# A change to a kernel

A Trainium2 kernel in raw Bass. Each change is traced through the code before it is run; then its result is given, and at the end why.

## The inputs

The reference program's inputs, by name, type and shape:

~~~text
L0_attn_x: float32 [8, 256, 256]
L0_attn_Wq: float32 [256, 2048]
L0_attn_Wk: float32 [256, 512]
L0_attn_Wv: float32 [256, 512]
L0_attn_Wo: float32 [2048, 256]
L0_attn_gq: float32 [128]
L0_attn_gk: float32 [128]
L0_ffn_gate_w: float32 [8, 256]
L0_ffn_w1: float32 [8, 176, 256]
L0_ffn_w2: float32 [8, 256, 176]
L0_ffn_w3: float32 [8, 176, 256]
L0_ffn_sw1: float32 [176, 256]
L0_ffn_sw2: float32 [256, 176]
L0_ffn_sw3: float32 [176, 256]
L0_ffn_expert_bias: float32 [8]
L0_c: float32 [8, 256]
L0_wmod: float32 [256, 1536]
L1_attn_w_q: float32 [128, 256]
L1_attn_w_k: float32 [128, 256]
L1_attn_w_v: float32 [128, 256]
L1_attn_w_o: float32 [256, 128]
L1_attn_gate: float32 [1]
L1_attn_M: float32 [128, 128]
L1_attn_z: float32 [128]
L1_ffn_norm_w: float32 [256]
L1_ffn_gate_w: float32 [16, 256]
L1_ffn_gate_b: float32 [16]
L1_ffn_w1: float32 [16, 512, 256]
L1_ffn_b1: float32 [16, 512]
L1_ffn_w2: float32 [16, 256, 256]
L1_ffn_b2: float32 [16, 256]
L1_c: float32 [8, 256]
L1_wmod: float32 [256, 1536]
~~~

## The kernel

This version passes the check below. Parts that the changes do not touch are left out, as marked.

~~~python
import numpy as np
import concourse.bass as bass
from concourse import mybir
from contextlib import ExitStack
ALU = mybir.AluOpType
ACT = mybir.ActivationFunctionType
AXX = mybir.AxisListType.X
F32 = mybir.dt.float32
BF16 = mybir.dt.bfloat16
U32 = mybir.dt.uint32
I32 = mybir.dt.int32
# ... lines 12 to 18 stand in the diff
    stage: name
    for name, stages in {
        "kv_on_pe": "k_mm v_mm k_t", "kv_on_dve": "k_var k_n k_out", "kv_on_act": "k_sq v_out",
        "rsqrt_on_pool": "ln_rs k_rs q_rs f_rs", "norm_on_dve": "ln_var ln_x",
        "mod_on_pe": "mod_mm modc_mm", "mod_on_dve": "silu mod_out mod_clamp mod_one modc_out",
        "route_on_pe": "f_t f_gate f_rank s_mm s_t", "route_on_act": "f_sq f_src f_ht f_hb f_gb f_sig f_exp s_tanh s_at",
# ... lines 25 to 31 stand in the diff
        "lin_on_pe": "qk_mm vv_mm ls_mm num o1_t wo1", "lin_on_dve": "el_min el_out ls_mask den o1", "lin_on_act": "el_exp vv_out o1_out",
        "res_on_dve": "res",
# ... lines 34 to 36 left out
ENGINE = {
    stage: (engine, float(weight))
    for engine, stages in {
        "PE": "n_mm .25 n_pre .2 n_sel .95 x_t .25 h_mm 1.8 y_mm .95 g_t .25 g_mm .95 h_t .45 k_mm 1.72 v_mm 1.72 k_t .45 mod_mm 1.72 modc_mm 3.6 f_t .45 f_gate .9 f_rank .4 s_mm 1.2 s_t .22 d_mm .3 d_t .5 d_y 2.7 "
              "p_t .33 scores .78 q_mm 1.73 q_ss .9 pv .65 wo .87 qk_mm 1.73 vv_mm .87 ls_mm .65 num .56 o1_t .22 wo1 .87",
        "ACT": "w_in 1.95 x_out .38 e_tanh .43 g_out .4 h_mod 1.05 k_sq 1.6 v_out .6 f_ht .62 f_hb .62 f_sig .2 f_sq .9 f_src .9 f_gb .6 f_exp .7 s_tanh .3 s_at .38 d_tanh .32 d_at .95 "
# ... lines 43 to 54 stand in the diff
        self.eng, self.passed = eng, {}
    def wait_ge(self, sem, value):
        if self.passed.get(sem.name, 0) < value:
            self.passed[sem.name] = value
            self.eng.wait_ge(sem, value)
class Chain:
    def __init__(self, sem):
        self.sem, self.n = sem, 0
    def up(self):
        self.n += 1
        return 1
class Plan:
# ... lines 67 to 69 left out
        self.free, self.held = list(POOLED), {}
        self.end.update({("in", load): t for load, t in LANDED.items()})
    def add(self, stage, *key, slot=0, by=1, bank=None, first=False, last=False):
        k = (stage, *key)
        sem = SIGNAL.get(stage, stage), slot
        n = self.count[sem] = self.count.get(sem, 0) + by
# ... lines 76 to 83 left out
    def chain(self, late, steps):
        self.chains.append([late, steps, next(steps), 0.0])
    def begin(self, c):
        late, steps, ask, ready = c
# ... lines 88 to 107 left out
    def run(self, until=None):
        while self.chains and (until is None or until not in self.end):
            best = None
            for c in self.chains:
                t, bank = self.begin(c)
                late = c[2].get("late", c[0])
# ... lines 114 to 138 left out
                self.chains.remove(c)
def do(stage, *key, **how):
    return {"do": (stage, *key), **how}
def lay_out():
    p = Plan()
    KV, LATE, EARLY, UNIT, FILL = 0.0, 0.0, 0.1, 0.1, 1.0
    def norm(k, b, *after):
        yield do("ln_var", k, b, after=after)
        yield do("ln_rs", k, b)
    def to_h(l, b, *after):
        yield from norm(2 * l, b, *after)
        yield do("ln_x", 2 * l, b, after=[("h_t", l, b - 1)] * (b > 0) + [("res", 1, b - 1)] * (l == 1 and b > 0))
# ... lines 151 to 176 left out
    def start_h():
        yield from to_h(0, 0, ("in", "x0"))
        for t in range(2):
            p.chain(KV, keys(0, t))
# ... lines 181 to 194 stand in the diff
            yield do("mod_out", l, n, bank=bk, last=True, after=[("mod_store", 0)] * l)
        for i in range(2):
            yield do("mod_clamp", l, i)
        yield do("mod_one", l)
        yield do("mod_store", l, slot=l, by=16)
# ... lines 200 to 208 stand in the diff
            yield from mod_rows(1)
    def queries():
# ... lines 211 to 237 left out
    def ffn0(b):
        prev = b > 0
# ... lines 240 to 258 left out
    def shared(b, i):
        bk = yield do("s_mm", b, i, first=True, after=[("f_ht", 0, b), ("in", "sw")] + [("s_x", b - 1, i)] * (b > 0))
        yield do("s_tanh", b, i, bank=bk)
        yield do("s_act", b, i, bank=bk, last=True)
        bk = yield do("s_t", b, i, first=True)
        yield do("s_at", b, i, bank=bk, last=True)
# ... lines 265 to 272 stand in the diff
        for e in range(r, 8, 2):
            room = [("d_t", b, 0, e // 4)] if i else [("d_t", b - 1, 1, e // 4)] * (b > 0)
# ... lines 275 to 281 left out
    def lin_attn(b):
# ... lines 283 to 300 left out
        f0 = yield do("wo1", b, first=True, after=[("bc", 1, b)])
        yield do("res", 1, b, bank=f0, last=True)
        p.chain(LATE, ffn1(b))
# ... lines 304 to 310 stand in the diff
        yield do("f_var", b)
        yield do("f_rs", b)
        yield do("f_src", b, after=[("f_send", 1, b - 1, 1, 3), ("f_t", 1, b - 1), ("g_t", b - 1)] * prev)
        yield do("f_gb", b, aside=True)
# ... lines 315 to 323 left out
        if b in (PART - 1, NB - 1):
            p.chain(LATE, spread(b // (NB - 1)))
        yield do("f_w", 1, b)
        p.chain(LATE, offsets(b))
# ... lines 328 to 334 stand in the diff
        bk = yield do("g_mm", b, first=True)
        yield do("g_add", b, bank=bk, last=True)
        yield do("f_gain", b, after=[("f_send", 1, b, 1, 3)] * (b == NB - 1))
        if b + 2 < NB:
            yield do("bc", 1, b + 2, slot=4 + b % 2, by=16, aside=True, after=[("f_gb", b)])
        yield do("f_x", b)
        yield do("store", b, by=16)
# ... lines 342 to 356 stand in the diff
        after = [("n_bi", 0), ("res", 0, NB - 1), ("store", PART - 1), ("f_send", 1, PART - 1, 1, 3)] + [("y_out", n - RINGS[0])] * (n >= RINGS[0])
        yield do("xb", n, slot=n % RINGS[0], by=16, after=after)
        if n + 1 < FIRST:
            p.chain(FILL, block(n + 1))
        yield do("x_t", n, bank=1, first=True, late=0.0, after=[("x_out", n - 1)] * (n > 0))
# ... lines 362 to 368 left out
        yield do("y_mm", n, bank=4 + n % 2, first=True, after=[("w2x", n)] + [("y_mm", n - 1)] * (n > 0))
        yield do("y_out", n, bank=4 + n % 2, last=True, after=[("y_add", n - 3)] * (n >= 3))
        yield do("y_add", n, slot=n % 2, by=16, after=[("y_add", n - 2)] * (n >= 2))
    def clamp(n):
        yield do("e_b", n, bank=2 + n % 2, last=True, after=[("e_a", n)] + [("y_mm", n - 3)] * (n >= 3))
    def weights_in():
        for n in range(FIRST):
            yield do("w_in", n, aside=True, after=[("w12",), ("n_bi", 0)] + [("h_mm", n - 2)] * (n >= 2))
    def weights_out():
        for n in range(FIRST):
            yield do("w2x", n, slot=n % 4, by=16, aside=True, after=[("n_bi", 0), ("res", 0, NB - 1)] + [("y_mm", n - 4)] * (n >= 4))
    def load_block(n):
        p.add("xb", n, slot=RINGS[0] + (n - FIRST) % RINGS[1], by=16)
    p.chain(KV, start_h())
    p.chain(KV, start())
    p.chain(LATE, fill())
# ... lines 385 to 423 left out
def build(nc, I, out):
    with ExitStack() as ctx:
# ... lines 426 to 433 left out
        own = {e: ctx.enter_context(nc.semaphore(f"{e}_own")) for e in ("dve", "act")}
        def done(stage, *key):
            slot, n = plan.value[(stage, *key)]
            return sems[slot], n
        def mine(stage, *key):
            return sems[plan.value[(stage, *key)][0]]
        bank = [ctx.enter_context(nc.psum_tensor(f"bank{i}", [128, 512], F32)) for i in range(8)]
# ... lines 441 to 447 stand in the diff
        BC = sb("BC", [128, 6, 1024])
        SC = sb("SC", [128, 10392])
# ... lines 450 to 458 left out
        def sc(a, n):
            return SC[:, a:a + n]
# ... lines 461 to 477 left out
        xnA = pair(RB[:, 4480:4992])
        resA = pair(RB[:, 4992:5504])
# ... lines 480 to 486 stand in the diff
        XB = (X[:, 0:12, :].rearrange("p t n -> p (t n)")[:, 0:530 * RINGS[0]].rearrange("p (r n) -> p r n", r=RINGS[0]),
              RC[:, 0:530 * RINGS[1]].rearrange("p (r n) -> p r n", r=RINGS[1]))
        F0, LA, F1 = 0, 5108, 7798
        hhT2 = tuple(sc(a, 512).rearrange("p (t c n) -> p t c n", t=2, c=2) for a in (F0, F1))
        xn2 = tuple(pair(sc(a + 512, 512)) for a in (F0, F1))
# ... lines 492 to 497 left out
        dact = sc(F0 + 3360, 704).bitcast(BF16).rearrange("p (h e n) -> p h e n", h=2, e=4)
        dactT = SC[0:88, F0 + 4064:F0 + 5088].bitcast(BF16).rearrange("p (h e c n) -> p h e c n", h=2, e=4, c=2)
        nw_ = free[:, 0:400], sc(F1, 400)
        h1, s1T, xnL = pair(sc(LA, 512)), pair(sc(LA + 1024, 512)), pair(sc(LA + 2178, 512))
        e1 = sc(LA + 512, 512)
# ... lines 503 to 509 stand in the diff
        mask1 = sb("mask1", [128, 384], BF16)
        onesf = sb("onesf", [128, 1])
# ... lines 512 to 551 left out
        zi = sb("zi", [1, 16], I32)
        bi = sb("bi", [1, 2, 2, 80], I32)
        def route(l):
            E, K = EXPERTS[l], TOPK[l]
            w = rt[:, l, :]
            v = {"w": w, "lg": pair(w[:, 8:8 + 2 * E]), "v8": pair(w[:, 40:56]), "ixf": pair(w[:, 56:72]), "gk": pair(w[:, 96:104]),
                 "dst": pair(w[:, 104:104 + 2 * K]), "pr": pair(w[:, 112:112 + 2 * E]), "sc": pair(w[:, 72:88]),
                 "oh": w[:, 144:144 + 2 * K * E].rearrange("p (t k e) -> p t k e", t=2, k=K),
                 "tmp": w[:, 272:272 + 2 * K * E].rearrange("p (t k e) -> p t k e", t=2, k=K), "Mj": Mj,
                 "xn": xn2[l], "hh": hh2[l], "hhT": hhT2[l]}
# ... lines 562 to 568 stand in the diff
        def table(i, n):
            part = n >= FIRST
            return bi[0:1, part, i, n - FIRST * part:n - FIRST * part + 1]
        def psum(stage, *key):
            return bank[plan.at[(stage, *key)]]
# ... lines 574 to 577 left out
        def modulate(eng, on, l, b):
            v = route(l)
            on.wait_ge(*done("ln_x", 2 * l + 1, b))
            on.wait_ge(*done("bc", l, b))
            if b:
                on.wait_ge(*(done("f_t", 0, b - 1) if l == 0 else done("f_x", b - 1)))
            eng.tensor_tensor(v["hh"], v["xn"], row(l, b, 512), ALU.mult).then_inc(mine("f_mul", l, b), 1)
        def shift(eng, on, l, b):
            v = route(l)
            on.wait_ge(*done("f_mul", l, b))
            eng.tensor_tensor(v["hh"], v["hh"], row(l, b, 256), ALU.add).then_inc(mine("f_add", l, b), 1)
# ... lines 589 to 596 left out
        def _(sp):
            on = Once(sp)
            sp.dma_start(cT[:, :, :, :].rearrange("p l c n -> p (l c n)"), I["cT"]).then_inc(L["cT"], 16)
            sp.dma_start(wmod[0][:, :, 0:512], wm[0][:, :, 0:512]).then_inc(L["wmA"], 16)
            sp.dma_start(Wk, I["L0_attn_Wk"].rearrange("(c p) n -> p c n", c=2)).then_inc(L["wk"], 16)
            sp.dma_start(Wv, I["L0_attn_Wv"].rearrange("(c p) n -> p c n", c=2)).then_inc(L["wv"], 16)
            sp.dma_start(Wq, I["L0_attn_Wq"].rearrange("(c p) n -> p c n", c=2)).then_inc(L["wq"], 16)
            sp.dma_start(X[:, 2:4, :], x_v[:, 2:4, :]).then_inc(L["x1"], 16)
            sp.dma_start(Wo, I["L0_attn_Wo"].rearrange("(h p) n -> p h n", p=128)).then_inc(L["wo"], 16)
            on.wait_ge(L["wq"], 16)
            for i in (2, 3, 4):
                lo, hi = x_part[i]
                sp.dma_start(X[:, lo:hi, :], x_v[:, lo:hi, :]).then_inc(L[f"x{i}"], 16)
            sp.dma_start(wmod[0][:, :, 512:1536], wm[0][:, :, 512:1536]).then_inc(L["wmB"], 16)
            sp.dma_start(wmod[1], wm[1]).then_inc(L["wm1"], 16)
            sp.dma_start(wqkv, I["wqkv"].rearrange("(c p) n -> p c n", c=2)).then_inc(L["small1"], 16)
            sp.dma_start(wo1, I["wo1"]).then_inc(L["small1"], 16)
            sp.dma_start(sw13[:, :, :], I["sw13"].rearrange("(c p) n -> p c n", c=2)).then_inc(L["sw"], 16)
            sp.dma_start(sw2[:, :, :], I["sw2"].rearrange("(c p) n -> p c n", c=2)).then_inc(L["sw"], 16)
            sp.dma_start(gw0[:, :, :].rearrange("p c n -> p (c n)"), I["gw0"]).then_inc(L["sw"], 16)
            sp.dma_start(gw1[:, :, :].rearrange("p c n -> p (c n)"), I["gw1"]).then_inc(L["small1"], 16)
            sp.dma_start(gb1[:, :], I["L1_ffn_gate_b"].rearrange("(a n) -> a n", a=1).broadcast_to([128, 16])).then_inc(L["small1"], 16)
            sp.dma_start(nw[:, :], I["nw"]).then_inc(L["small1"], 16)
            sp.dma_start(b1[:, :, :].rearrange("p j e -> p (j e)"), I["b1"]).then_inc(L["bias"], 16)
            sp.dma_start(b2[:, :], I["L1_ffn_b2"]).then_inc(L["bias"], 16)
            sp.dma_start(Mz[:, 0:128], I["L1_attn_M"]).then_inc(L["small1"], 16)
            sp.dma_start(Mz[:, 128:129], I["L1_attn_z"].rearrange("(p a) -> p a", a=1)).then_inc(L["small1"], 16)
            sp.dma_start(gat[:, 0:1], I["L1_attn_gate"].rearrange("(a n) -> a n", a=1).broadcast_to([128, 1])).then_inc(L["small1"], 16)
            def mod_store(l):
                on.wait_ge(*done("mod_one", l))
                sp.dma_start(modD[l], mrow[:, :]).then_inc(mine("mod_store", l), 16)
            def bc(l, b):
# ... lines 629 to 656 stand in the diff
                    for sent in sent_first():
                        on.wait_ge(*sent)
                    on.wait_ge(*done("store", PART - 1))
                    on.wait_ge(*done("res", 0, NB - 1))
                    on.wait_ge(*done("wo", NU - 1))
                    if n >= RINGS[0]:
# ... lines 663 to 669 stand in the diff
                    if n >= FIRST + RINGS[1]:
                        on.wait_ge(*done("y_out", n - RINGS[1]))
                r = sp.value_load(table(1, n), min_val=0, max_val=16 * REG)
                sp.dma_start(rows(n)[:, 0:ROW], xsD[bass.ds(r, 128), :]).then_inc(mine("xb", n), 16)
            def w2x(n):
                on.wait_ge(*done("n_bi", n >= FIRST))
                on.wait_ge(*done("res", 0, NB - 1))
                on.wait_ge(*done("wo", NU - 1))
# ... lines 678 to 680 left out
                sp.dma_start(W2[:, n % 4, :, :].rearrange("p c n -> p (c n)"), I["w2b"][bass.ds(r, 1), :, :].rearrange("a p n -> p (a n)")).then_inc(mine("w2x", n), 16)
            def w12():
                on.wait_ge(*done("wo", NU - 1))
                on.wait_ge(*done("res", 0, NB - 1))
                for q in range(4):
                    sp.dma_start(W1[:, 4 * q:4 * q + 4, :, :].rearrange("p e c n -> p (e c n)"), I["w1"][:, 4096 * q:4096 * q + 4096]).then_inc(mine("w12"), 16)
            def store(b):
# ... lines 688 to 694 stand in the diff
            on.wait_ge(*done("store", NB - 1))
            on.wait_ge(*done("merge"))
        @block.tensor
        def _(pe):
            on = Once(pe)
            def clear(*stage):
                held = plan.turn[stage]
                if held is not None:
                    on.wait_ge(*done(*held))
            def h_t(l, b):
                ps, x = psum("h_t", l, b), (xnA, xnL)[l]
                on.wait_ge(*done("ln_x", 2 * l, b))
# ... lines 707 to 744 left out
            def modc_mm(l):
# ... lines 746 to 751 left out
                m.then_inc(mine("modc_mm", l), 1)
            def f_t(l, b):
                v = route(l)
                on.wait_ge(*done("f_add" if l == 0 else "f_src", *((l, b) if l == 0 else (b,))))
# ... lines 756 to 834 left out
            def scores(u):
# ... lines 836 to 845 left out
                pe.matmul(diagonal, identb, triadd.unsqueeze(1).broadcast_to([128, 2, 128]), start=False, stop=True, skip_group_check=True).then_inc(mine("scores", u), 1)
# ... lines 847 to 855 left out
            def q_ss(p):
                on.wait_ge(*done("q_sq", p))
# ... lines 858 to 870 left out
            def wo(u):
# ... lines 872 to 900 left out
            def h_mm(n):
# ... lines 902 to 985 left out
        def _(act):
# ... lines 987 to 989 left out
            def silu_t(l):
# ... lines 991 to 994 left out
            def tables():
# ... lines 996 to 1053 left out
            def gate_t():
                on.wait_ge(L["small1"], 128)
                act.activation(gat[:, 1:2], gat[:, 0:1], ACT.Tanh, scale=0.5).then_inc(mine("gate_t"), 1)
            def f_sq(b):
# ... lines 1058 to 1062 left out
            def f_src(b):
                v = route(1)
                on.wait_ge(*done("f_rs", b))
                if b:
                    on.wait_ge(*done("f_send", 1, b - 1, 1, 3))
# ... lines 1068 to 1072 left out
            def f_gb(b):
                on.wait_ge(*done("bc", 1, b))
                if b:
                    on.wait_ge(*done("f_send", 1, b - 1, 1, 3))
                act.activation(route(1)["src"][:, :, 273:529], row(1, b, 768), ACT.Copy, scale=0.5).then_inc(mine("f_gb", b), 1)
# ... lines 1078 to 1109 left out
            def f_sig(b):
                v = route(0)
                on.wait_ge(*done("f_gate", 0, b))
                act.activation(v["sc"], pair(psum("f_sig", b)[:, 0:16]), ACT.Tanh, scale=0.5).then_inc(mine("f_sig", b), 1)
# ... lines 1114 to 1125 left out
            def w_in(n):
                on.wait_ge(*done("n_bi", n >= FIRST))
                on.wait_ge(*done("w12"))
                on.wait_ge(L["small1"], 128)
                if n >= 2:
                    on.wait_ge(*done("h_mm", n - 2))
# ... lines 1132 to 1134 left out
                m.then_inc(mine("w_in", n), 1)
            def x_out(n):
                on.wait_ge(*done("x_t", n))
                if n >= 2:
                    on.wait_ge(*done("h_mm", n - 2))
# ... lines 1140 to 1153 left out
            def vv_out(b):
                on.wait_ge(*done("vv_mm", b))
                on.wait_ge(*done("ones_v"))
# ... lines 1157 to 1172 left out
        def _(dve):
            on, ch, ex = Once(dve), Chain(own["dve"]), {}
# ... lines 1175 to 1177 left out
            def silu(l):
                on.wait_ge(*done("silu_t", l))
# ... lines 1180 to 1182 left out
            def modc_out(l):
                on.wait_ge(*done("modc_mm", l))
                dve.tensor_copy(modT[:, l, 0:2, :], pair(psum("modc_out", l)[:, 0:16])).then_inc(ch.sem, ch.up())
                dve.tensor_scalar(modT[:, l, 2:4, :], pair(psum("modc_out", l)[:, 16:32]), 1.0, None, ALU.add).then_inc(mine("modc_out", l), 1)
            def mod_out(l, n):
                on.wait_ge(*done("mod_mm", l, n))
                if l == 1:
                    on.wait_ge(*done("mod_store", 0))
# ... lines 1191 to 1204 left out
            def ln_var(k, b):
# ... lines 1206 to 1208 left out
                elif k == 1:
                    on.wait_ge(*done("res", 0, b))
                elif k == 2:
                    on.wait_ge(*done("s_x", b, 1))
                else:
                    on.wait_ge(*done("res", 1, b))
# ... lines 1215 to 1221 left out
            def ln_x(k, b):
                j = 2 * b
                on.wait_ge(*done("ln_rs", k, b))
# ... lines 1225 to 1228 left out
                elif k == 2:
                    dst = xnL
                    on.wait_ge(*done("bc", 1, 0))
                    if b:
                        on.wait_ge(*done("h_t", 1, b - 1))
                        on.wait_ge(*done("res", 1, b - 1))
# ... lines 1235 to 1241 stand in the diff
                        on.wait_ge(*(done("f_mul", 0, b - 1) if k == 1 else done("f_sq", b - 1)))
                for t in range(2):
                    m = dve.tensor_scalar(dst[:, t, :], X[:, j + t, :], mv[:, j + t, 0:1], rs[:, j + t, 1:2], ALU.subtract, ALU.mult)
                m.then_inc(mine("ln_x", k, b), 1)
            def f_mul(l, b):
                if not (l == 0 and b < NB - 1):
                    modulate(dve, on, l, b)
            def f_add(l, b):
                if not (l == 0 and b < NB - 1):
                    shift(dve, on, l, b)
            def f_var(b):
                w = rt[:, 1, :]
                on.wait_ge(*done("f_sq", b))
                dve.tensor_scalar(w[:, 2:4], w[:, 0:2], 1.0 / 256, 1e-5, ALU.mult, ALU.add).then_inc(mine("f_var", b), 1)
            def f_top(l, b):
                v, E = route(l), EXPERTS[l]
                if l == 0:
                    on.wait_ge(*done("f_sig", b))
                    on.wait_ge(L["tables"], 112)
                    dve.tensor_scalar(v["sc"], v["sc"], 0.5, 0.5, ALU.mult, ALU.add).then_inc(ch.sem, ch.up())
                    on.wait_ge(ch.sem, ch.n)
                    dve.tensor_tensor(v["lg"], v["sc"], ebias[:, :].unsqueeze(1).broadcast_to([128, 2, E]), ALU.add).then_inc(ch.sem, ch.up())
                else:
                    on.wait_ge(*done("f_gate", l, b))
                    dve.tensor_tensor(v["lg"], pair(psum("f_top", l, b)[:, 0:2 * E]), gb1[:, :].unsqueeze(1).broadcast_to([128, 2, E]), ALU.add).then_inc(ch.sem, ch.up())
# ... lines 1267 to 1277 left out
            def f_hot(l, b):
# ... lines 1279 to 1282 left out
                on.wait_ge(L["tables"], 112)
                dve.tensor_tensor(v["oh"], iotaE[:, 0:E].unsqueeze(1).unsqueeze(1).broadcast_to([128, 2, K, E]),
                                  v["ixf"][:, :, 0:K].unsqueeze(3).broadcast_to([128, 2, K, E]), ALU.is_equal).then_inc(ch.sem, ch.up())
# ... lines 1286 to 1294 left out
            def f_gw(b):
# ... lines 1296 to 1300 left out
                dve.tensor_tensor(v["pr"], v["pr"], v["sc"], ALU.mult).then_inc(ch.sem, ch.up())
# ... lines 1302 to 1325 left out
            def f_w(l, b):
                v = route(l)
                on.wait_ge(*done("f_sum", l, b))
                dve.tensor_tensor(v["gk"], v["gk"], v["w"][:, 92:94].unsqueeze(2).broadcast_to([128, 2, 4]), ALU.mult).then_inc(ch.sem, ch.up())
# ... lines 1330 to 1333 left out
                dve.tensor_tensor(v["tmp"], v["oh"], v["gk"].unsqueeze(3).broadcast_to([128, 2, 4, 16]), ALU.mult).then_inc(ch.sem, ch.up())
                on.wait_ge(ch.sem, ch.n)
                dve.tensor_reduce(v["src"][:, :, 257:273], v["tmp"].rearrange("p t k e -> p t e k"), AXX, ALU.add).then_inc(mine("f_w", l, b), 1)
            def f_pos(l, b):
# ... lines 1338 to 1340 left out
                dve.tensor_tensor(v["pr"], pair(psum("f_pos", l, b)[:, 0:2 * E]), baseE[:, 0:E].unsqueeze(1).broadcast_to([128, 2, E]), ALU.add).then_inc(ch.sem, ch.up())
                on.wait_ge(ch.sem, ch.n)
                dve.tensor_tensor(v["tmp"], v["oh"], v["pr"].unsqueeze(2).broadcast_to([128, 2, K, E]), ALU.mult).then_inc(ch.sem, ch.up())
                on.wait_ge(ch.sem, ch.n)
                dve.tensor_reduce(v["dst"], v["tmp"], AXX, ALU.add).then_inc(ch.sem, ch.up())
                on.wait_ge(ch.sem, ch.n)
                if b:
                    on.wait_ge(*done("f_send", l, b - 1, 1, K - 1))
# ... lines 1349 to 1353 left out
                on.wait_ge(ch.sem, ch.n)
                dve.tensor_tensor(a[:, 0:176], a[:, 176:352], ps[:, 176:352], ALU.mult).then_inc(mine("s_act", b, i), 1)
# ... lines 1356 to 1362 stand in the diff
                on.wait_ge(*done("k_sq", b, t))
                dve.tensor_scalar(ss[:, t, 4:8], ss[:, t, 0:4], 1.0 / 128, 1e-6, ALU.mult, ALU.add).then_inc(mine("k_var", b, t), 1)
            def k_n(b, t):
                ps = psum("k_n", b, t)
                on.wait_ge(*done("k_rs", b, t))
# ... lines 1368 to 1372 left out
                dve.tensor_tensor(kn[:, t, :].rearrange("p (g n) -> p g n", g=4), ps[:, :].rearrange("p (g n) -> p g n", g=4),
                                  kr[:, t, 0:4].unsqueeze(2).broadcast_to([128, 4, 128]), ALU.mult).then_inc(mine("k_n", b, t), 1)
# ... lines 1375 to 1381 left out
            def b1_one():
                on.wait_ge(L["bias"], 32)
                dve.tensor_scalar(b1[:, 2:4, :], b1[:, 2:4, :], 1.0, None, ALU.add).then_inc(mine("b1_one"), 1)
# ... lines 1385 to 1389 left out
            def gate():
                on.wait_ge(*done("gate_t"))
                dve.tensor_scalar(gat[:, 2:3], gat[:, 1:2], 0.5, 0.5, ALU.mult, ALU.add).then_inc(ch.sem, ch.up())
                dve.tensor_scalar(gat[:, 3:4], gat[:, 1:2], -0.5, 0.5, ALU.mult, ALU.add).then_inc(mine("gate"), 1)
            def zrow():
                on.wait_ge(*done("zrow_0"))
                on.wait_ge(L["tables"], 112)
                dve.tensor_copy(zt[:, 256:257].bitcast(U32), tokid[:, 16:17]).then_inc(mine("zrow"), 1)
# ... lines 1398 to 1402 left out
            def q_var(p):
                on.wait_ge(*done("q_ss", p))
                if p >= 2:
                    on.wait_ge(*done("q_rs", p - 2))
                dve.tensor_scalar(qs[:, p % 2, 0:4], psum("q_var", p)[:, 0:4], 128e-6, None, ALU.add).then_inc(mine("q_var", p), 1)
            def s_max(u):
# ... lines 1409 to 1414 left out
                on.wait_ge(*done("q_rs", u // 2))
                dve.scalar_tensor_tensor(s[:, 2:4], s[:, 0:2], -1.0, rq, ALU.mult, ALU.mult).then_inc(mine("s_max", u), 1)
            def s_rec(u):
                s = sm[:, u % 4, :]
# ... lines 1419 to 1425 stand in the diff
                    on.wait_ge(*done("h_t", 1, b))
                for t in range(2):
                    j = 2 * b + t
                    dve.tensor_tensor(tmp[:, t, :], ps[:, t * 256:t * 256 + 256], g, ALU.mult).then_inc(ch.sem, ch.up())
# ... lines 1430 to 1433 left out
                m.then_inc(mine("res", l, b), 1)
            def n_blk(part):
                ps, w, E = psum("n_blk", part), nw_[part], 16
                on.wait_ge(*done("n_mm", part))
                if part:
                    on.wait_ge(*done("f_t", 1, NB - 1))
# ... lines 1440 to 1446 stand in the diff
                on.wait_ge(ch.sem, ch.n)
                dve.tensor_copy(w[0:E, 0:1], spi[0:E, 1:2]).then_inc(ch.sem, ch.up())
# ... lines 1449 to 1452 left out
                dve.tensor_copy(spb[0:E, 0:1], w[0:E, 0:1]).then_inc(mine("n_blk", part), 1)
            def n_tab(part):
# ... lines 1455 to 1465 left out
                else:
                    dve.tensor_scalar(used[0:E, 1:2], w[0:E, 1:2], -1.0, float(FIRST), ALU.mult, ALU.add).then_inc(ch.sem, ch.up())
# ... lines 1468 to 1471 left out
            def n_bi(part):
# ... lines 1473 to 1477 left out
                dve.tensor_tensor(bi[0:1, part, 1, :], ps[0:1, 0:80], w[0:1, 320:400], ALU.add).then_inc(mine("n_bi", part), 1)
            def expert(n):
                on.wait_ge(*done("n_bi", n >= FIRST))
                return dve.value_load(table(0, n), min_val=0, max_val=15)
            def e_a(n):
                if n in (0, FIRST):
                    ex[n] = expert(n)
                on.wait_ge(*done("b1_one"))
                on.wait_ge(*done("h_mm", n))
# ... lines 1487 to 1507 left out
            def y_out(n):
                on.wait_ge(*done("y_mm", n))
                on.wait_ge(*done("xb", n))
                if n >= 3:
                    on.wait_ge(*done("y_add", n - 3))
                dve.tensor_copy(to[:, n % 3:n % 3 + 1], rows(n)[:, 256:257].bitcast(U32)).then_inc(ch.sem, ch.up())
                on.wait_ge(ch.sem, ch.n)
                dve.scalar_tensor_tensor(YB[:, n % 3, :], psum("y_out", n)[:, 0:256], rows(n)[:, bass.ds(ex[n] + 257, 1)], rows(n)[:, 273:529], ALU.mult, ALU.mult).then_inc(mine("y_out", n), 1)
            def ones_v():
                dve.memset(V1[:, :, 128:129], 1.0).then_inc(mine("ones_v"), 1)
# ... lines 1518 to 1531 left out
            def den(b, t):
# ... lines 1533 to 1536 left out
                if t == 1:
# ... lines 1538 to 1542 left out
                    on.wait_ge(*done("gate"))
# ... lines 1544 to 1561 left out
        def _(pool):
# ... lines 1563 to 1568 left out
            def ln_rs(k, b):
                on.wait_ge(*done("ln_var", k, b))
                pow_half(rs[:, 2 * b:2 * b + 2, 1], rs[:, 2 * b:2 * b + 2, 0], 2, mine("ln_rs", k, b))
            def k_rs(b, t):
                on.wait_ge(*done("k_var", b, t))
                pow_half(kr[:, t, 0:4], ss[:, t, 4:8], 4, mine("k_rs", b, t))
            def q_rs(p):
# ... lines 1576 to 1579 left out
            def f_rs(b):
                on.wait_ge(*done("f_var", b))
                pow_half(rt[:, 1, 4:6], rt[:, 1, 2:4], 2, mine("f_rs", b))
            def q_sq(p):
# ... lines 1584 to 1587 left out
                pool.tensor_tensor(sq, q, q, ALU.mult).then_inc(mine("q_sq", p), 1)
            def f_mul(l, b):
                if l == 0 and b < NB - 1:
                    modulate(pool, on, l, b)
            def f_add(l, b):
                if l == 0 and b < NB - 1:
                    shift(pool, on, l, b)
            def f_gain(b):
                v = route(1)
                on.wait_ge(*done("g_add", b))
                pool.tensor_tensor(v["hh"], v["hh"], row(1, b, 768), ALU.mult).then_inc(mine("f_gain", b), 1)
            def f_x(b):
                x = X[:, 2 * b:2 * b + 2, :]
                on.wait_ge(*done("f_gain", b))
                pool.tensor_tensor(x, x, route(1)["hh"], ALU.add).then_inc(mine("f_x", b), 1)
            def f_send(l, b, i, k):
# ... lines 1604 to 1616 stand in the diff
                on.wait_ge(*done("acc_zero"))
                on.wait_ge(*done("store", (PART if n < FIRST else NB) - 1))
                if n >= 2:
                    on.wait_ge(*done("y_add", n - 2))
                pool.indirect_dma_start((out_r, accD)[n % 2], bass.IndirectOffsetOnAxis(to[:, n % 3:n % 3 + 1], 0), YB[:, n % 3, :], None,
                                        bounds_check=2047, oob_is_err=False, compute_op=ALU.add).then_inc(mine("y_add", n), 16)
            def merge():
                on.wait_ge(*done("y_add", NBLK - 2))
                on.wait_ge(*done("y_add", NBLK - 1))
                for i in range(4):
# ... lines 1627 to 1633 stand in the diff
def consts():
    k = np.arange(128)
# ... lines 1636 to 1679 left out
~~~

## The check

Each version is built for the chip and then run in the instruction-level simulator with its race detector on. The run must end, and the outputs must be finite and agree with the reference within bounds. A version can fail by a data race, a semaphore race, a deadlock, NaN or inf, wrong values, a read of memory that it has not written, or a refusal by the build. The simulator fills memory that was never written with NaN and refuses most reads of bytes that still belong to an earlier tile. The race detector takes semaphore waits and drains, with what follows from them, as order. Queue order serves between TensorE's matmuls and transposes, except in the row-tile case below; on another engine it does not order a compute instruction's write after an earlier compute instruction's read, whatever the distance. It also counts as data races, when nothing orders them, two engines on one PSUM bank and 32-partition quadrant, reads included; two matmuls from different row tiles of one tiling mode into one bank and quadrant; and two Pool instructions in which different Q7 cores both read or both write the same 16 partitions, the cores being counted from each operand's start partition. A wait on an engine's compute instruction covers its earlier compute instructions. Most reads of SBUF or PSUM bytes last written under another tensor's name are refused, padding included.

## Change 1, to the kernel above

~~~diff
--- before.py
+++ after.py
@@ -12,7 +12,7 @@
 NB, NT, NU = 8, 16, 128
 EXPERTS, TOPK = (8, 16), (2, 4)
 NBLK, REG, ROW = 79, 2048 + 128, 529
-FIRST, PART = 24, 6
+FIRST, PART = 22, 6
 RINGS = 5, 11
 POOLED = (0, 6, 7)
 SIGNAL = {
@@ -25,7 +25,7 @@
         "route_on_dve": "f_var f_top f_hot f_gw f_sum f_macc f_w f_pos s_act s_x",
         "dense_on_pe": "d_mm d_t d_y", "dense_on_act": "d_tanh d_at", "dense_on_dve": "d_act",
         "gain_on_pool": "f_gain f_x",
-        "set_on_act": "silu_t gate_t", "set_on_dve": "b1_one gate zrow ones_v", "set_on_pool": "zeros zrow_0",
+        "set_on_act": "silu_t gate_t", "set_on_dve": "b1_one gate zrow ones_v", "set_on_pool": "zeros w0_in zrow_0",
         "count_on_pe": "n_mm n_pre n_sel", "count_on_dve": "n_blk n_tab n_bi",
         "block_on_pe": "x_t h_mm y_mm", "block_on_act": "w_in x_out e_tanh", "block_on_dve": "e_a e_b e_g e_act y_out",
         "b2_on_pe": "g_t g_mm", "b2_on_dve": "g_add",
@@ -43,12 +43,12 @@
                "silu_t .3 gate_t .2 s_exp 1.15 p_tout .5 p_norm .82 o_out .4 el_exp .64 vv_out .4 o1_out .4",
         "DVE": "n_blk .9 n_tab 1.0 n_bi .5 e_a .65 e_b .7 e_g .43 e_act .43 y_out .5 g_add .75 silu .4 b1_one .1 gate .2 zrow .13 ones_v .06 mod_out .7 mod_clamp 1.5 mod_one .3 modc_out .3 ln_var 1.25 ln_x .76 f_var .2 f_top 1.05 f_hot .75 f_gw .5 f_sum .3 f_macc .2 f_w .9 f_pos .95 "
                "s_act .72 s_x .88 d_act .7 k_var .18 k_n .7 k_out .75 q_out .7 q_var .18 s_max .84 s_rec .18 res 1.7 el_min .7 el_out .7 ls_mask .56 den .65 o1 .7",
-        "POOL": "y_add 1.6 zeros .3 zrow_0 1.9 ln_rs .75 k_rs 1.05 q_rs 1.05 f_rs .75 q_sq 1.08 f_mul 1.3 f_add 1.3 f_gain 1.1 f_x 1.15 f_send 1.2",
-        "SP": "pad 1.2 w12 2.0 xb 1.2 w2x 1.2 store .1 bc .1 mod_store .1 acc_zero 2.8 zrow_store 8.0",
+        "POOL": "y_add 1.6 zeros .3 w0_in 1.6 zrow_0 .5 ln_rs .75 k_rs 1.05 q_rs 1.05 f_rs .75 q_sq 1.08 f_mul 1.3 f_add 1.3 f_gain 1.1 f_x 1.15 f_send 1.2",
+        "SP": "clear 2.0 w12 2.0 xb 1.2 w2x 1.2 store .1 bc .1 mod_store .1 acc_zero 2.8 zrow_store 2.0",
     }.items()
     for stage, weight in zip(stages.split()[::2], stages.split()[1::2])
 }
-HOP, LANDING = 0.2, {"bc": 5.0, "mod_store": 4.0, "pad": 3.0, "w12": 22.0, "xb": 3.2, "w2x": 3.5, "y_add": 4.0, "f_send": 3.0, "store": 4.0}
+HOP, LANDING = 0.2, {"bc": 5.0, "mod_store": 4.0, "clear": 14.0, "w12": 22.0, "xb": 3.2, "w2x": 3.5, "y_add": 4.0, "f_send": 3.0, "store": 4.0}
 LANDED = {"x0": 4.5, "cT": 4.0, "wmA": 6.0, "wk": 10.0, "wv": 11.5, "wq": 17.0, "wo": 24.0, "x": 30.0, "wmB": 45.0, "wm1": 50.0, "sw": 55.0, "small1": 55.0, "tables": 20.0, "w0": 60.0}
 class Once:
     def __init__(self, eng):
@@ -181,14 +181,18 @@
             p.chain(KV, values(0, t))
     def fill():
         yield do("zeros")
-        yield do("zrow_0", after=[("in", "wo")])
-        yield do("zrow", after=[("in", "tables")])
+        yield do("w0_in", after=[("in", "wo")])
         yield do("ones_v")
         yield do("acc_zero", by=16)
-        yield do("zrow_store", by=32)
         yield do("gate_t", after=[("in", "small1")])
         yield do("gate")
         yield do("b1_one")
+    def no_rows():
+        yield do("zrow_0", after=[("modc_mm", 1)])
+        yield do("zrow", after=[("in", "tables")])
+        yield do("zrow_store", by=16)
+        for j in range(REG // 128):
+            yield do("clear", j, slot=j, by=16)
     def mod_rows(l):
         for n in range(3):
             bk = yield do("mod_mm", l, n, first=True, after=[("silu", l), ("in", "wm1" if l else "wmB")])
@@ -200,9 +204,9 @@
         if l == 1:
             bk = yield do("modc_mm", 1, first=True)
             yield do("modc_out", 1, bank=bk, last=True)
-            yield do("bc", 0, 3, slot=3, by=16, aside=True)
             for b in range(2):
                 yield do("bc", 1, b, slot=4 + b, by=16, aside=True)
+            p.chain(LATE, no_rows())
         else:
             for b in range(3):
                 yield do("bc", 0, b, slot=b, by=16, aside=True)
@@ -265,8 +269,8 @@
         bk = yield do("d_y", b, i, first=True, after=[("d_at", b, i, 0), ("d_at", b, i, 1)])
         yield do("s_x", b, i, bank=bk, last=True)
         if i == 1:
-            if b + 4 < NB:
-                yield do("bc", 0, b + 4, slot=b, by=16, after=[("s_x", b, 0)], aside=True)
+            if b + 3 < NB:
+                yield do("bc", 0, b + 3, slot=b % 3, by=16, after=[("s_x", b, 0)], aside=True)
             p.chain(LATE, lin_attn(b))
     def dense(b, i, r):
         before = [("d_act", b, 0, 6 + r)] if i else [("d_act", b - 1, 1, 6 + r)] * (b > 0)
@@ -304,7 +308,7 @@
     def ffn1(b):
         prev = b > 0
         yield from norm(3, b)
-        yield do("ln_x", 3, b, after=[("zrow_store",), ("acc_zero",)] * (b == 0) + [("f_sq", b - 1)] * prev)
+        yield do("ln_x", 3, b, after=[("acc_zero",)] * (b == 0) + [("f_sq", b - 1)] * prev)
         yield do("f_mul", 1, b, after=[("f_x", b - 1)] * prev)
         yield do("f_add", 1, b)
         yield do("f_sq", b)
@@ -328,7 +332,7 @@
         yield do("f_pos", 1, b, bank=bk, last=True, after=[("f_rank", 1, b)])
         for i in range(2):
             for k in range(4):
-                yield do("f_send", 1, b, i, k, slot=b % 4, by=16, aside=True, after=[("f_gb", b)])
+                yield do("f_send", 1, b, i, k, slot=b % 4, by=16, aside=True, after=[("f_gb", b), ("clear", 2 * b + 1)])
     def offsets(b):
         bk = yield do("g_t", b, first=True)
         yield do("g_out", b, bank=bk, last=True, after=[("g_mm", b - 1)] * (b > 0))
@@ -342,15 +346,10 @@
     def spread(part):
         bk = yield do("n_mm", part, first=True, after=[("s_x", PART - 1, 1)] + [("f_t", 1, NB - 1), ("f_gate", 1, NB - 1)] * part)
         yield do("n_blk", part, bank=bk)
-        if part:
-            p.chain(LATE, fill_up())
         yield do("n_pre", part, bank=bk)
         yield do("n_tab", part, bank=bk)
         yield do("n_sel", part, bank=bk)
         yield do("n_bi", part, bank=bk, last=True)
-    def fill_up():
-        for ex in range(16):
-            yield do("pad", ex, by=16, aside=True)
     def last_weights():
         yield do("w12", by=64, after=[("wo", NU - 1), ("res", 0, NB - 1)])
     def block(n):
@@ -441,7 +440,6 @@
         modD = [nc.dram_tensor(f"modD{l}", (8, 1536), F32, kind="Internal").ap() for l in range(2)]
         xsD = nc.dram_tensor("xsD", (128 + 16 * REG, ROW), F32, kind="Internal").ap()
         accD = nc.dram_tensor("accD", (2048, 256), F32, kind="Internal").ap()
-        zD = nc.dram_tensor("zD", (128, ROW), F32, kind="Internal").ap()
         RA = sb("RA", [128, 16384])
         RB = sb("RB", [128, 12608])
         X = sb("X", [128, NT, 256])
@@ -480,7 +478,8 @@
         WS = RB[:, 0:2048].rearrange("p (r c n) -> p r c n", r=2, c=2)
         W2 = RB[:, 2048:4096].rearrange("p (r c n) -> p r c n", r=4, c=2)
         XT, AA = (RB[:, 4096 + 512 * i:4608 + 512 * i].rearrange("p (r n) -> p r n", r=2) for i in range(2))
-        free = BC[:, 0:2, :].rearrange("p b n -> p (b n)")
+        free = BC[:, 2:4, :].rearrange("p b n -> p (b n)")
+        zt = BC[:, 3, 0:ROW]
         AC = free[:, 0:512].rearrange("p (r n) -> p r n", r=2)
         AB, YB = (free[:, 512 + 768 * i:1280 + 768 * i].rearrange("p (r n) -> p r n", r=3) for i in range(2))
         wmod = [BC[:, 3 * l:3 * l + 3, :].rearrange("p b n -> p (b n)").rearrange("p (c n) -> p c n", c=2) for l in range(2)]
@@ -503,7 +502,7 @@
         V1, A1 = pair(sc(LA + 1536, 258)), sc(LA + 1794, 384)
         o1b, O1T = pair(e1[:, 0:256]), e1[:, 256:512]
         mrow, mtmp = SC[0:8, LA:LA + 1536], SC[0:8, F1 + 1024:F1 + 1536]
-        zz, zt = sc(F1, 256), sc(F1 + 256, 529)
+        zz = sc(F1, 256)
         ident = sb("ident", [128, 128])
         cb16 = sb("cb16", [128, 128 * 4], BF16)
         identb, triadd, ustrict, ones_b = (cb16[:, 128 * i:128 * i + 128] for i in range(4))
@@ -562,7 +561,7 @@
             v["src"] = v["hh"] if l == 0 else xsc.rearrange("p (t n) -> p t n", t=2)
             return v
         def row(l, b, a):
-            return BC[:, (b % 4, 4 + b % 2)[l], a:a + 256].unsqueeze(1).broadcast_to([128, 2, 256])
+            return BC[:, (b % 3, 4 + b % 2)[l], a:a + 256].unsqueeze(1).broadcast_to([128, 2, 256])
         def rows(n):
             part = n >= FIRST
             return XB[part][:, (n - FIRST * part) % RINGS[part], :]
@@ -629,28 +628,26 @@
                 on.wait_ge(*done("mod_store", l))
                 if l == 0 and b < 3:
                     on.wait_ge(*done("mod_mm", 0, 2))
-                elif l == 0 and b >= 4:
-                    on.wait_ge(*done("s_x", b - 4, 1))
-                    on.wait_ge(*done("f_add", 0, b - 4))
+                elif l == 0 and b >= 3:
+                    on.wait_ge(*done("s_x", b - 3, 1))
+                    on.wait_ge(*done("f_add", 0, b - 3))
                 elif l == 1 and b >= 2:
                     on.wait_ge(*done("f_gain", b - 2))
                     on.wait_ge(*done("f_gb", b - 2))
                     on.wait_ge(*done("f_add", 1, b - 2))
                 else:
                     on.wait_ge(*done("modc_mm", 1))
-                sp.dma_start(BC[:, (b % 4, 4 + b % 2)[l], :], modD[l][b:b + 1, 512:1536].broadcast_to([128, 1024])).then_inc(mine("bc", l, b), 16)
+                sp.dma_start(BC[:, (b % 3, 4 + b % 2)[l], :], modD[l][b:b + 1, 512:1536].broadcast_to([128, 1024])).then_inc(mine("bc", l, b), 16)
             def acc_zero():
                 on.wait_ge(*done("zeros"))
                 sp.dma_start(accD.rearrange("(a p) n -> p a n", p=128), zz.unsqueeze(1).broadcast_to([128, 16, 256])).then_inc(mine("acc_zero"), 16)
             def zrow_store():
                 on.wait_ge(*done("zrow"))
-                sp.dma_start(zD, zt).then_inc(mine("zrow_store"), 16)
                 sp.dma_start(xsD[0:128, :], zt).then_inc(mine("zrow_store"), 16)
-            def pad(ex):
-                on.wait_ge(*done("n_blk", 1))
-                on.wait_ge(*done("zrow_store"))
-                r = sp.value_load(zi[0:1, ex:ex + 1], min_val=128, max_val=128 + 16 * REG - 128)
-                sp.dma_start(xsD[bass.ds(r, 128), :], zD).then_inc(mine("pad", ex), 16)
+            def clear(j):
+                on.wait_ge(*done("zrow"))
+                to_rows = xsD[128:128 + 16 * REG, :].rearrange("(e a p) n -> a p e n", e=16, p=128)
+                sp.dma_start(to_rows[j], zt.unsqueeze(1).broadcast_to([128, 16, ROW])).then_inc(mine("clear", j), 16)
             def xb(n):
                 if n < FIRST:
                     on.wait_ge(*done("n_bi", 0))
@@ -663,7 +660,8 @@
                         on.wait_ge(*done("y_out", n - RINGS[0]))
                 else:
                     on.wait_ge(*done("n_bi", 1))
-                    on.wait_ge(*done("pad", 15))
+                    on.wait_ge(*done("clear", REG // 128 - 1))
+                    on.wait_ge(*done("zrow_store"))
                     for sent in all_sent():
                         on.wait_ge(*sent)
                     on.wait_ge(*done("wo1", NB - 1))
@@ -688,7 +686,7 @@
                 on.wait_ge(*done("f_x", b))
                 sp.dma_start(out_v[:, b, :, :], X[:, 2 * b:2 * b + 2, :]).then_inc(mine("store", b), 16)
             run = {"mod_store": mod_store, "bc": bc, "acc_zero": acc_zero, "zrow_store": zrow_store,
-                   "pad": pad, "xb": xb, "w12": w12, "w2x": w2x, "store": store}
+                   "clear": clear, "xb": xb, "w12": w12, "w2x": w2x, "store": store}
             for stage, *key in plan.order:
                 if stage in run:
                     run[stage](*key)
@@ -1235,7 +1233,6 @@
                 else:
                     dst = xn2[k // 2]
                     if k == 3 and b == 0:
-                        on.wait_ge(*done("zrow_store"))
                         on.wait_ge(*done("acc_zero"))
                         on.wait_ge(*done("bc", 1, 0))
                     if b:
@@ -1356,7 +1353,7 @@
             def s_x(b, i):
                 a, j = sact[:, i, 0:256], 2 * b + i
                 on.wait_ge(*done("d_y", b, i))
-                dve.tensor_tensor(a, psum("s_x", b, i)[:, 0:256], BC[:, b % 4, 768:1024], ALU.mult).then_inc(ch.sem, ch.up())
+                dve.tensor_tensor(a, psum("s_x", b, i)[:, 0:256], BC[:, b % 3, 768:1024], ALU.mult).then_inc(ch.sem, ch.up())
                 on.wait_ge(ch.sem, ch.n)
                 dve.tensor_tensor(X[:, j, :], X[:, j, :], a, ALU.add).then_inc(mine("s_x", b, i), 1)
             def k_var(b, t):
@@ -1419,7 +1416,7 @@
                 on.wait_ge(*done("s_exp", u))
                 dve.reciprocal(s[:, 6:8], s[:, 4:6]).then_inc(mine("s_rec", u), 1)
             def res(l, b):
-                ps, tmp, g = psum("res", l, b), (resA, xnL)[l], BC[:, (b % 4, 4 + b % 2)[l], 0:256]
+                ps, tmp, g = psum("res", l, b), (resA, xnL)[l], BC[:, (b % 3, 4 + b % 2)[l], 0:256]
                 on.wait_ge(*(done("wo", 16 * b + 15) if l == 0 else done("wo1", b)))
                 on.wait_ge(*done("bc", l, b))
                 if l == 1:
@@ -1440,7 +1437,7 @@
                     on.wait_ge(*done("f_gate", 1, NB - 1))
                     dve.tensor_tensor(zi[0:1, 0:E], ps[0:1, 16:16 + E], baseE[0:1, 0:E], ALU.add).then_inc(ch.sem, ch.up())
                 else:
-                    on.wait_ge(*done("f_add", 0, 4))
+                    on.wait_ge(*done("f_add", 0, PART - 1))
                 dve.tensor_scalar(spi[0:E, 0:1], ps[0:E, 0:1], 127.0 * part, None, ALU.add).then_inc(ch.sem, ch.up())
                 on.wait_ge(ch.sem, ch.n)
                 dve.tensor_scalar(spi[0:E, 1:2], spi[0:E, 0:1], 7, None, ALU.logical_shift_right).then_inc(ch.sem, ch.up())
@@ -1604,13 +1601,17 @@
                 on.wait_ge(*done("f_pos", 1, b))
                 on.wait_ge(*done("f_w", 1, b))
                 on.wait_ge(*done("f_gb", b))
+                on.wait_ge(*done("clear", 2 * b))
+                on.wait_ge(*done("clear", 2 * b + 1))
                 pool.indirect_dma_start(xsD[:, :], bass.IndirectOffsetOnAxis(pu[:, i, k:k + 1], 0), route(1)["src"][:, i, 0:ROW], None).then_inc(mine("f_send", l, b, i, k), 16)
             def zeros():
                 pool.memset(zz, 0.0).then_inc(mine("zeros"), 1)
-            def zrow_0():
+            def w0_in():
                 on.wait_ge(L["wo"], 16)
                 pool.dma_start(w13[:, :, :, :].rearrange("p c e n -> p c (e n)"), I["w13"].rearrange("(c p) n -> p c n", c=2)).then_inc(L["w0"], 16)
                 pool.dma_start(w2[:, :, :, :].rearrange("p c e n -> p c (e n)"), I["w2"].rearrange("(c p) n -> p c n", c=2)).then_inc(L["w0"], 16)
+            def zrow_0():
+                on.wait_ge(*done("modc_mm", 1))
                 pool.memset(zt, 0.0).then_inc(mine("zrow_0"), 1)
             def y_add(n):
                 on.wait_ge(*done("y_out", n))
@@ -1627,7 +1628,7 @@
                     pool.dma_start(out_r[512 * i:512 * i + 512, :].rearrange("(a c) n -> a (c n)", c=8), accD[512 * i:512 * i + 512, :].rearrange("(a c) n -> a (c n)", c=8),
                                    accum_op=ALU.add, max_dma_last_dim=8192).then_inc(mine("merge"), 16)
             run = {"ln_rs": ln_rs, "k_rs": k_rs, "q_rs": q_rs, "f_rs": f_rs, "q_sq": q_sq, "f_mul": f_mul, "f_add": f_add, "f_gain": f_gain, "f_x": f_x,
-                   "f_send": f_send, "zeros": zeros, "zrow_0": zrow_0, "y_add": y_add, "merge": merge}
+                   "f_send": f_send, "zeros": zeros, "w0_in": w0_in, "zrow_0": zrow_0, "y_add": y_add, "merge": merge}
             for stage, *key in plan.order:
                 if stage in run:
                     run[stage](*key)
~~~

### Trace

1. Hunks in order.
 - FIRST goes from 24 to 22.
 - SIGNAL and ENGINE gain `w0_in` on Pool and `clear` on SP; `pad` goes.
 - `fill` is split. A new chain `no_rows` adds `zrow_0`, `zrow`, `zrow_store` (16) and `clear` j = 0..16, one semaphore slot each.
 - `bc(0, 3)` leaves `mod_rows`. Later rows come from `b + 3`, in BC slot `b % 3`.
 - `ln_x 3` loses its `zrow_store` wait.
 - `f_send` waits `clear` 2b and 2b+1.
 - `fill_up`, `pad` and `zD` go.
 - `free` moves from BC[0:2] to BC[2:4]. `zt` moves from SC to BC[:, 3, 0:529].
 - `xb` of part 1 waits `clear` 16 and `zrow_store`.
 - `row`, `s_x` and `res` index with `b % 3`. `n_blk(0)` waits `f_add(0, 5)`.

2. Block counts. Part 0 covers six b of 256 tokens with 4 choices, 6144 rows. The whole 128-row blocks over 16 experts are at least (6144 - 16·127)/128 = 32.1, so at least 33. FIRST = 22 is therefore always filled with full blocks, and no part-0 `xb` needs the pad rows xsD[0:128]. In total 8192/128 + 15 = 79 = NBLK. Part 1 has 57 blocks, within 80 table columns. This closes by count, and it also covers the missing `zrow_store` wait for part-0 `xb`.

3. BC slots 0..2 as a ring of three. `bc(0, 3)` overwrites slot 0. Its readers are `res(0, 0)` and `s_x(0, *)` on DVE, and `f_mul`/`f_add(0, 0)` on Pool. SP waits `done("s_x", b - 3, 1)` and `done("f_add", 0, b - 3)`; the `s_x` wait covers earlier DVE work. The middle trip b = 5 goes to slot 2 after b = 2. The last, b = 7, goes to slot 1 after b = 4. For b < 3 SP waits `mod_mm(0, 2)`, as the branch already read. Could the later load deadlock `res(0, 3)`? The plan lines placing `res` are left out. The load is yielded after `s_x(0, 1)` in the same form as the former b + 4 load, and no printed line shows a cycle.

4. `n_blk(0)` writes nw_[0] = BC slot 2, columns 0:400. Slot 2's last user is b = 5. `f_add(0, PART - 1)` is waited. `s_x(5, 1)` is ordered through `ln_var(2, 5)` (`done("s_x", b, 1)`) and the routing of b = 5 that the count rests on. Slots 0 and 1 hold b = 6 and b = 7, outside `free`. No overlap remains there.

5. Writing `zt` in slot 3. wmod[1] occupies BC slots 3..5; its last reader on PE is `modc_mm(1)`. Pool waits `done("modc_mm", 1)` before the memset, and PE order covers the earlier `mod_mm` reads. DVE `zrow` waits `zrow_0`. SP `zrow_store` and `clear` wait `zrow`. No `bc` writes slot 3 now. All bytes are under the name BC. These writes are ordered.

6. The clear DMA. xsD[128:] has 16·2176 rows; "(e a p) n -> a p e n" gives 17 slices of [128, 16, 529], and the source is [128, 16, 529] by broadcast. That makes 2048 row runs over 16 engines, 128 each, far under the descriptor limit. The shapes are legal. HWDGE may issue it: no cast, no accumulate.

7. DRAM order in xsD. After b, a rank within an expert is below 256(b+1), so `f_send(b)` touches row blocks 0..2b+1. Over successive b, Pool has waited for `clear` 0..2b+1, each with its own semaphore. For b = 0 these are 0 and 1; for b = 5, up to 11; for b = 7, up to 15. Later clears go to disjoint rows. Part-0 `xb` reads full blocks sent by b ≤ 5 and waits `sent_first`. Part-1 `xb` waits `clear` 16, `zrow_store` and `all_sent`. The destination side closes.

8. The source side of those DMAs. Who overwrites `zt`, and when? `free` = BC[:, 2:4] flattened. AB = free[512:1280], so AB[2] = slot 3, 0:256. YB = free[1280:2048], so YB[0] = slot 3, 256:512, and YB[1] = slot 3, 512:768. `zt` covers slot 3, 0:529. So `y_out(0)` writes YB[0] over columns that every `clear` and `zrow_store` read.

9. Is that write ordered after the reads? `y_out(0)` waits `y_mm(0)` and `xb(0)`; the `y_add` wait begins at n = 3. `xb(0)` waits `n_bi(0)`, `sent_first`, `store(5)`, `res(0, 7)` and `wo(127)`. Through `f_send` up to b = 5 this carries `clear` 0..11. Clears 12..15 are waited by `f_send` of b = 6 and 7. `clear` 16 has its own slot, and its only wait is `done("clear", REG // 128 - 1)` on SP, in the branch n ≥ 22. `zrow_store` is also waited only there. SP meets that wait after issuing `xb(0)`..`xb(21)`, and nothing carries it back to `y_out(0)`. Unseen DVE lines are unchanged, and a `clear` stage did not exist for them to wait on.

10. Could SP queue order serve? `clear` 16 is issued before `xb(0)`, and both use 128 partitions. The Trainium skill's page "DMA: Bandwidth & Descriptors" says a later descriptor's completion on one queue of one engine implies that earlier ones finished reading, so silicon would probably be safe. The check, however, takes semaphore waits and drains as order, and the same page names the completion semaphore as the order an author has. Whether the detector also credits read order within a queue is not shown. The removed `zrow_store` wait in `ln_x(3, 0)` guarded exactly this kind of reuse when `zt` lay in SC; the new place has no counterpart.

11. Other places. `zz` stays in SC F1, and `acc_zero` is still waited in `ln_x(3, 0)`. The weight loads in `w0_in` keep their `wo` wait. `zi` is still written, without a reader, which is harmless. Seventeen more semaphores are added, and `pad`'s and that of `bc` slot 3 go; the total cannot be formed. Indirect sends beside clears touch disjoint rows, as the old pads did beside sends.

12. Weighing. Values, DRAM order and slot rotation hold. The fault met first is the write after read on BC slot 3: `y_out(0)` (then AB[2] and YB[1]) against the reads of `zt` by `clear` 16 and `zrow_store`, which no semaphore orders. The forecast is a data race, with a pass left open if the detector credits queue read order from `xb(0)`.

Verdict before the run: it fails with a data race (chance of passing: 35 in 100).

### Result

The version deadlocked.

~~~text
DeadlockException: Deadlock detected!
simulate(): machine quiescent with 37 timeline(s) still parked — deadlock:
  Core 0: DVE is stuck at I-13282 (EventSemaphore, just before kernel.py:1394): set_on_pool_0 (Sem100) is 2 and must be >= 3. Everything found on this core that 
~~~

## Trying a fix

The message, cut after "this core that", leaves DVE before `set_on_pool_0` at 2, needing 3. Change 1 puts `w0_in` in `set_on_pool` between `zeros` and `zrow_0`, so the plan counts 1, 2, 3 and `zrow` waits for 3. The two DMAs of `w0_in` increment only `L["w0"]`; the two memsets raise the shared semaphore to 2. Nothing supplies the third increment. The plan must count none for `w0_in`; an increment on a Pool instruction would serve too, but no stage waits on it. `clear` and `zrow_store` do increment theirs. Behind this stands the race of steps 8 and 9: `xb(0)` must also wait for `clear` 16 and `zrow_store`, in plan and code, before the block stages overwrite `zt`.

~~~diff
--- before.py
+++ after.py
@@ -182,5 +182,5 @@
     def fill():
         yield do("zeros")
-        yield do("w0_in", after=[("in", "wo")])
+        yield do("w0_in", by=0, after=[("in", "wo")])
         yield do("ones_v")
         yield do("acc_zero", by=16)
@@ -354,5 +354,5 @@
         yield do("w12", by=64, after=[("wo", NU - 1), ("res", 0, NB - 1)])
     def block(n):
-        after = [("n_bi", 0), ("res", 0, NB - 1), ("store", PART - 1), ("f_send", 1, PART - 1, 1, 3)] + [("y_out", n - RINGS[0])] * (n >= RINGS[0])
+        after = [("n_bi", 0), ("res", 0, NB - 1), ("store", PART - 1), ("f_send", 1, PART - 1, 1, 3), ("clear", REG // 128 - 1), ("zrow_store",)] + [("y_out", n - RINGS[0])] * (n >= RINGS[0])
         yield do("xb", n, slot=n % RINGS[0], by=16, after=after)
         if n + 1 < FIRST:
@@ -654,4 +654,6 @@
                     for sent in sent_first():
                         on.wait_ge(*sent)
+                    on.wait_ge(*done("clear", REG // 128 - 1))
+                    on.wait_ge(*done("zrow_store"))
                     on.wait_ge(*done("store", PART - 1))
                     on.wait_ge(*done("res", 0, NB - 1))
~~~

With no count for `w0_in`, `zrow_0` has value 2, which the second memset reaches. The plan places `clear` 16 before `xb(0)`, so the new SP waits should not block their own producers, and `y_out` inherits both through `xb`. Risks are the left-out planner's handling of `by=0`, an order in the plan shifted by the later `xb`, and an unseen conflict in the ring of three. These leave a pass likelier than a failure. Chance of passing: 72 in 100.

The patched version passed the check.

The run confirms that `by=0` brings `zrow_0` within reach; no chip ran it. The patch cures the deadlock. It adds more order than needed: "`xb(0)` must also wait" is false where `clear` 16 and `zrow_store` are already ahead of `xb(0)` in SP's queue on the same 16 engines. That race was never reported, and the waits were not tested alone. They give up `xb(0)` overlapping the last clears; the plan edge only fixes the issue order.

## Why change 1 failed

The deciding rule comes from the code: the counts that `add` plans for a shared semaphore must equal the increments that the engine programs issue. Before the change the weight loads sat inside `zrow_0`, whose memset gave that stage's single increment, so the two agreed. A chip would hang as well; the Trainium skill's page "Debugging Trainium Hangs" lists unsatisfiable semaphore waits as a cause.

The trace in hindsight. Step 1 noted that `SIGNAL` and `ENGINE` gain `w0_in`, and no step counted what that does. Step 5 then said "DVE `zrow` waits `zrow_0`" and took the wait as satisfiable. Step 11 looked at `w0_in` only for its `wo` wait. The printed code was enough: `n = self.count[sem] = self.count.get(sem, 0) + by`, a `yield` without `by`, and a body with only `.then_inc(L["w0"], 16)`.

The fault ranked first in steps 8, 9 and 12 was not what stopped the run. The overlap in bytes is real, but step 9's "nothing carries it back to `y_out(0)`" leaves out the queue. Within one ring a later packet's write comes after an earlier packet's read. Both `clear` and `xb` have 128 partitions outermost and so use all 16 engines. If `clear` 16 and `zrow_store` are issued first, the completion of `xb(0)` therefore covers their reads, and `y_out(0)` waits for it. That issue order rests on the plan, and before the patch no printed line fixed it for `clear` 12 to 16; step 10 took it as given for `clear` 16. Step 9 also names the waits of `f_send` of b = 6 and 7 for clears 12 to 15, but no printed line makes `xb(0)` or `y_out(0)` wait for those sends. Those clears stand as `clear` 16 does. Step 10 came close and left open what the detector credits. The patch adds semaphore waits for `clear` 16 and `zrow_store` only. Clears 12 to 15 have their own semaphores, and on the printed lines their reads are covered because the later write of `clear` 16 in the same rings comes after them. Whether a left-out wait also orders them cannot be told, so the pass does not settle what the detector credits.

To carry over. When a stage is split or added under a semaphore shared by several stages, sum the increments that the engine code really issues and compare them with the planned count before trusting any later wait on that semaphore.
